# A change to a kernel

A Trainium2 kernel in Tile for eight cores. Each change is traced through the code before it is run; then its result is given, and at the end why.

## The inputs

From the reference program:

~~~python
kernel_name = 'mk_seq_preln_d1_jaxref_r4_3f6865'
~~~

The reference program's inputs, by name, type and shape, before any split over the cores:

~~~text
L0_attn_x: bfloat16 [8, 1024, 256]
L0_attn_Wq: bfloat16 [256, 256]
L0_attn_bq: bfloat16 [256]
L0_attn_Wk: bfloat16 [256, 256]
L0_attn_bk: bfloat16 [256]
L0_attn_Wv: bfloat16 [256, 256]
L0_attn_bv: bfloat16 [256]
L0_attn_Wo: bfloat16 [256, 256]
L0_attn_bo: bfloat16 [256]
L0_attn_dp_w1: bfloat16 [256, 128]
L0_attn_dp_b1: bfloat16 [128]
L0_attn_ln_g: bfloat16 [128]
L0_attn_ln_b: bfloat16 [128]
L0_attn_dp_w2: bfloat16 [128, 1]
L0_attn_dp_b2: bfloat16 [1]
L0_attn_g_w1: bfloat16 [1, 16]
L0_attn_g_b1: bfloat16 [16]
L0_attn_g_w2: bfloat16 [16, 1]
L0_attn_g_b2: bfloat16 [1]
L0_ffn_gate_w: bfloat16 [8, 256]
L0_ffn_gate_bias: bfloat16 [8]
L0_ffn_w1: bfloat16 [8, 128, 256]
L0_ffn_w2: bfloat16 [8, 256, 128]
L0_ffn_w3: bfloat16 [8, 128, 256]
L0_ffn_shared_gate_w: bfloat16 [256, 256]
L0_ffn_shared_up_w: bfloat16 [256, 256]
L0_ffn_shared_down_w: bfloat16 [256, 256]
~~~

## The kernel

This version passes the check below.

~~~python
import concourse.bass as bass
import concourse.tile as tile
from concourse import mybir
from concourse.kernels.custom_comms.mesh import tile_mesh_allgather_device
from concourse.masks import make_identity
BF = mybir.dt.bfloat16
HF = mybir.dt.float16
F32 = mybir.dt.float32
ACTF = mybir.ActivationFunctionType
ALU = mybir.AluOpType
AX = mybir.AxisListType
S = 1024
E = 256
NB = 8
H = 16
EPS = 1e-5
SHIFT = 24.0
GROUPS = [list(range(8))]
def input_shard_spec():
    w = ("core_a", "core_b", "hbm")
    return {
        "L0_attn_x": (w, None, None),
        "L0_ffn_w1": (w, None, None),
        "L0_ffn_w2": (w, None, None),
        "L0_ffn_w3": (w, None, None),
        "L0_ffn_shared_gate_w": (w, None),
        "L0_ffn_shared_up_w": (w, None),
        "L0_ffn_shared_down_w": (w, None),
    }
CHUNKS = [(0, 2), (2, 2), (4, 2), (6, 1), (7, 1)]
LAG = 2
def kernel(tc, ins, outs):
    nc = tc.nc
    out = outs[0]
    a = {k[len("L0_attn_"):]: v[:] for k, v in ins.items() if k.startswith("L0_attn_")}
    f = {k[len("L0_ffn_"):]: v[:] for k, v in ins.items() if k.startswith("L0_ffn_")}
    V, G, A, T = nc.vector, nc.gpsimd, nc.scalar, nc.tensor
    with (
        tc.sbuf_pool(name="const", bufs=1) as cp,
        tc.sbuf_pool(name="big", bufs=1) as bp,
        tc.sbuf_pool(name="work", bufs=2) as wp,
        tc.sbuf_pool(name="pp", bufs=18) as ppool,
        tc.tile_pool(name="dr", bufs=2, space=bass.MemoryType.DRAM) as drp,
        tc.psum_pool(name="ps_s", bufs=2) as ps_s,
        tc.psum_pool(name="ps_o", bufs=1) as ps_o,
        tc.psum_pool(name="ps_f", bufs=2) as ps_f,
        tc.psum_pool(name="ps_a", bufs=1) as ps_a,
    ):
        def pf(shape, dt=F32):
            return ps_f.tile(shape, dt, name="pf", tag="pf")
        def pa(shape, dt=F32):
            return ps_a.tile(shape, dt, name="pa", tag="pa")
        x_sb = bp.tile([128, NB, E], BF, name="x_sb")
        xr = a["x"][0].rearrange("(b p) e -> p b e", p=128)
        def load(eng, name, shape, src):
            t = cp.tile(shape, BF, name=name)
            eng.dma_start(out=t[:], in_=src)
            return t
        def bcast(eng, name, n, src):
            t = cp.tile([128, n], BF, name=name)
            eng.dma_start(out=t[:], in_=src.partition_broadcast(128))
            return t
        SY, AC = nc.sync, nc.scalar
        SY.dma_start(out=x_sb[:, 0:2, :], in_=xr[:, 0:2, :])
        wk = load(AC, "wk", [128, 2, E], a["Wk"].rearrange("(k p) d -> p k d", p=128))
        bk = load(SY, "bk", [128, 2], a["bk"].rearrange("(c p) -> p c", p=128))
        wq = load(SY, "wq", [128, 2, E], a["Wq"].rearrange("(k p) d -> p k d", p=128))
        AC.dma_start(out=x_sb[:, 2:8, :], in_=xr[:, 2:8, :])
        bq = load(SY, "bq", [128, 2], a["bq"].rearrange("(c p) -> p c", p=128))
        wvh = cp.tile([128, 2, 384], BF, name="wvh")
        AC.dma_start(out=wvh[:, :, 256:384], in_=a["dp_w1"].rearrange("(k p) d -> p k d", p=128))
        SY.dma_start(out=wvh[:, :, 0:256], in_=a["Wv"].rearrange("(k p) d -> p k d", p=128))
        bvh = cp.tile([128, 384], BF, name="bvh")
        AC.dma_start(out=bvh[:, 256:384], in_=a["dp_b1"].partition_broadcast(128))
        SY.dma_start(out=bvh[:, 0:256], in_=a["bv"].partition_broadcast(128))
        w1n = load(SY, "w1n", [128, E], f["w1"][0])
        w3n = load(SY, "w3n", [128, E], f["w3"][0])
        w2n = load(SY, "w2n", [128, 2, 128], f["w2"][0].rearrange("(j p) f -> p j f", p=128))
        shn = cp.tile([96, E], BF, name="shn")
        for i, n_ in enumerate(("shared_gate_w", "shared_up_w", "shared_down_w")):
            SY.dma_start(out=shn[32 * i:32 * i + 32, :], in_=f[n_])
        gv = cp.tile([128, 3], BF, name="gv")
        SY.dma_start(out=gv[:, 0:1], in_=a["ln_g"].rearrange("(p o) -> p o", o=1))
        SY.dma_start(out=gv[:, 1:2], in_=a["ln_b"].rearrange("(p o) -> p o", o=1))
        SY.dma_start(out=gv[:, 2:3], in_=a["dp_w2"])
        dpb2 = bcast(SY, "dpb2", 1, a["dp_b2"])
        gw1 = bcast(SY, "gw1", 16, a["g_w1"].rearrange("o h -> (o h)"))
        gb1 = bcast(SY, "gb1", 16, a["g_b1"])
        gw2 = bcast(SY, "gw2", 16, a["g_w2"].rearrange("h o -> (h o)"))
        gb2 = bcast(SY, "gb2", 1, a["g_b2"])
        wo = load(SY, "wo", [128, 2, E], a["Wo"].rearrange("(k p) d -> p k d", p=128))
        bo = bcast(SY, "bo", E, a["bo"])
        gbias = bcast(SY, "gbias", 8, f["gate_bias"])
        gwn = load(SY, "gwn", [8, E], f["gate_w"])
        mhalf = cp.tile([128, 8], F32, name="mhalf")
        G.memset(mhalf[:], -0.5)
        ident = cp.tile([128, 128], BF, name="ident")
        make_identity(nc, ident[:])
        identh = cp.tile([128, 128], HF, name="identh")
        G.tensor_copy(identh[:], ident[:])
        nshift = cp.tile([128, 1], F32, name="nshift")
        G.memset(nshift[:], -SHIFT)
        hm8 = cp.tile([128, 8], HF, name="hm8")
        G.memset(hm8[:], 1.0)
        G.affine_select(out=hm8[:], in_=hm8[:], pattern=[[-16, 8]], compare_op=ALU.is_ge, fill=0.0, base=0, channel_multiplier=1)
        G.affine_select(out=hm8[:], in_=hm8[:], pattern=[[16, 8]], compare_op=ALU.is_ge, fill=0.0, base=15, channel_multiplier=-1)
        hm = cp.tile([128, 8, 256], HF, name="hm")
        bkf = cp.tile([128, 2], F32, name="bkf")
        gvf = cp.tile([128, 2], F32, name="gvf")
        def rstd_of(var, n, name):
            r = wp.tile([128, n], F32, name=name)
            ve = wp.tile([128, n], F32, name=name + "e")
            V.tensor_scalar(ve[:], var, EPS, None, ALU.add)
            G.tensor_tensor(r[:], ve[:], mhalf[:, 0:n], ALU.pow)
            return r
        xnT = bp.tile([128, 2, S], HF, name="xnT")
        kT = bp.tile([128, 2, S], HF, name="kT")
        qm = [bp.tile([128, 8, S], HF, name=f"qm{c}") for c in range(2)]
        def ln_stats(u0, nu):
            nb = 2 * nu
            mv = wp.tile([128, nb, 2], F32, name=f"mv{nu}", bufs=1)
            sts = []
            for bi in range(nb):
                st = wp.tile([128, 6], F32, name="st", bufs=6)
                V.bn_stats(out=st[:], in_=x_sb[:, 2 * u0 + bi, :])
                sts.append(st)
            for bi in range(nb):
                V.bn_aggr(out=mv[:, bi, :], in_=sts[bi][:])
            return mv, rstd_of(mv[:, :, 1], nb, f"rs{nu}")
        def ln_norm(u, mv, rs, i0):
            xn = wp.tile([128, 2, E], HF, name="xn", bufs=3)
            for bi in range(2):
                i = i0 + bi
                V.tensor_scalar(xn[:, bi, :], x_sb[:, 2 * u + bi, :], mv[:, i, 0:1], rs[:, i:i + 1], ALU.subtract, ALU.mult)
            pt = pf([128, 2, 256], HF)
            for j in range(2):
                for bi in range(2):
                    T.transpose(pt[:, j, bi * 128:(bi + 1) * 128], xn[:, bi, j * 128:(j + 1) * 128], identh[:])
            return pt
        def ln_evict(u, pt, on_act):
            dst = xnT[:, :, u * 256:(u + 1) * 256]
            if on_act:
                A.copy(dst, pt[:])
            else:
                V.tensor_copy(dst, pt[:])
        def qk_unit(u, on_act):
            t0 = u * 256
            for w, bias, is_k in ((wk, bk, True), (wq, bq, False)):
                p = pf([128, 2, 256], F32)
                for c in range(2):
                    for k in range(2):
                        T.matmul(p[:, c, :], w[:, k, c * 128:(c + 1) * 128], xnT[:, k, t0:t0 + 256], start=(k == 0), stop=(k == 1))
                if is_k and on_act:
                    for c in range(2):
                        A.activation(kT[:, c, t0:t0 + 256], p[:, c, :], ACTF.Identity, bias=bkf[:, c:c + 1])
                elif is_k:
                    V.tensor_tensor(kT[:, :, t0:t0 + 256], p[:], bias[:, :, None].to_broadcast([128, 2, 256]), ALU.add)
                else:
                    q = wp.tile([128, 2, 256], HF, name="q")
                    V.tensor_tensor(q[:], p[:], bias[:, :, None].to_broadcast([128, 2, 256]), ALU.add)
                    for c in range(2):
                        V.tensor_tensor(qm[c][:, :, t0:t0 + 256], q[:, c, None, :].to_broadcast([128, 8, 256]), hm[:], ALU.mult)
        vp = bp.tile([128, NB, H, 17], HF, name="vp")
        gate = bp.tile([128, NB], F32, name="gate")
        hv = bp.tile([128, NB, 384], HF, name="hv")
        mvh = bp.tile([128, NB, 2], F32, name="mvh")
        def vh_block(b):
            p = pf([128, 384], F32)
            for k in range(2):
                T.matmul(p[:], xnT[:, k, b * 128:(b + 1) * 128], wvh[:, k, :], start=(k == 0), stop=(k == 1))
            V.tensor_tensor(hv[:, b, :], p[:], bvh[:], ALU.add)
        def h_stats(b):
            st = wp.tile([128, 6], F32, name="sth", bufs=4)
            V.bn_stats(out=st[:], in_=hv[:, b, 256:384])
            V.bn_aggr(out=mvh[:, b, :], in_=st[:])
        def gate_path(fill1, fill2):
            r = rstd_of(mvh[:, :, 1], 8, "rh")
            fill1()
            pt = pa([128, NB, 128], HF)
            for b in range(NB):
                hn = wp.tile([128, 128], HF, name="hn", bufs=3)
                V.tensor_scalar(hn[:], hv[:, b, 256:384], mvh[:, b, 0:1], r[:, b:b + 1], ALU.subtract, ALU.mult)
                T.transpose(pt[:, b, :], hn[:], identh[:])
            hg = wp.tile([128, NB, 128], HF, name="hg", bufs=1)
            A.activation(hg[:], pt[:], ACTF.Gelu, scale=gvf[:, 0:1], bias=gvf[:, 1:2])
            fill2()
            pd = pf([128, NB], F32)
            for b in range(NB):
                T.matmul(pd[:, b:b + 1], hg[:, b, :], gv[:, 2:3], start=True, stop=True)
            dr = wp.tile([128, NB], F32, name="dr", bufs=1)
            V.tensor_scalar(dr[:], pd[:], dpb2[:, 0:1], None, ALU.add)
            g1 = wp.tile([128, NB, 16], F32, name="g1", bufs=1)
            V.tensor_tensor(g1[:], dr[:, :, None].to_broadcast([128, NB, 16]), gw1[:, None, :].to_broadcast([128, NB, 16]), ALU.mult)
            V.tensor_tensor(g1[:], g1[:], gb1[:, None, :].to_broadcast([128, NB, 16]), ALU.add)
            g2 = wp.tile([128, NB, 16], F32, name="g2", bufs=1)
            A.activation(g2[:], g1[:], ACTF.Gelu)
            V.tensor_tensor(g2[:], g2[:], gw2[:, None, :].to_broadcast([128, NB, 16]), ALU.mult)
            g3 = wp.tile([128, NB], F32, name="g3", bufs=1)
            V.tensor_reduce(g3[:], g2[:], AX.X, ALU.add)
            V.tensor_scalar(g3[:], g3[:], gb2[:, 0:1], None, ALU.add)
            A.activation(gate[:], g3[:], ACTF.Tanh)
            for b in range(4):
                V.tensor_scalar(vp[:, b, :, 0:16], hv[:, b, 0:256].rearrange("p (h d) -> p h d", d=16), gate[:, b:b + 1], None, ALU.mult)
            for b in range(4, 8):
                G.tensor_tensor(vp[:, b, :, 0:16], hv[:, b, 0:256].rearrange("p (h d) -> p h d", d=16),
                                gate[:, b:b + 1, None].to_broadcast([128, 16, 16]), ALU.mult)
        wmine = bp.tile([128, 960], BF, name="wmine")
        wall = bp.tile([128, 8, 960], BF, name="wall")
        gwT = bp.tile([128, 2, 8], BF, name="gwT")
        thr8 = cp.tile([128, 8, 8], F32, name="thr8")
        sel = cp.tile([8, 8, 128], HF, name="sel")
        def late_consts():
            G.memset(thr8[:], 0.0)
            G.affine_select(out=thr8[:], in_=thr8[:], pattern=[[-1, 8], [1, 8]], compare_op=ALU.is_ge, fill=-1e-37, base=0, channel_multiplier=0)
            G.memset(sel[:], 1.0)
            G.affine_select(out=sel[:], in_=sel[:], pattern=[[-1, 8], [0, 128]], compare_op=ALU.is_equal, fill=0.0, base=0, channel_multiplier=1)
        wsh = bp.tile([128, 2, 2, 256], BF, name="wsh")
        def weight_prep():
            p = pa([128, 960], BF)
            for i, s_ in enumerate([w1n[:, 0:128], w1n[:, 128:256], w3n[:, 0:128], w3n[:, 128:256], w2n[:, 0, :], w2n[:, 1, :]]):
                T.transpose(p[:, i * 128:(i + 1) * 128], s_, ident[:])
            for j in range(2):
                T.transpose(p[:, 768 + j * 96:768 + (j + 1) * 96], shn[:, j * 128:(j + 1) * 128], ident[0:96, 0:96])
            A.copy(wmine[:], p[:])
            tile_mesh_allgather_device(tc, wall[:], wmine[:], "R p f -> S p R f", replica_groups=GROUPS)
        def weight_tail():
            for j in range(2):
                for i in range(2):
                    o = 768 + j * 96 + i * 32
                    G.tensor_copy(wsh[:, i, j, :].rearrange("p (r f) -> p r f", f=32), wall[:, :, o:o + 32])
            p2 = pa([128, 2, 8], BF)
            for j in range(2):
                T.transpose(p2[:, j, :], gwn[:, j * 128:(j + 1) * 128], ident[0:8, 0:8])
            V.tensor_copy(gwT[:], p2[:])
        def up_w(e, which, j):
            if e < 8:
                o = which * 256 + j * 128
                return wall[:, e, o:o + 128]
            k = e - 8
            return wsh[:, which, j, k * 128:(k + 1) * 128]
        def down_w(e):
            if e < 8:
                return wall[:, e, 512:768]
            o = 768 + (e - 8) * 96 + 64
            return wall[:, :, o:o + 32]
        x2 = bp.tile([128, NB, E], F32, name="x2")
        oT = bp.tile([128, 2, S], HF, name="oT")
        fin = bp.tile([128, NB, E], BF, name="fin")
        def tiles_of(ci):
            qb0, nqb = CHUNKS[ci]
            for c in range(2):
                for kb in range(qb0 + nqb):
                    skip = max(0, kb - qb0)
                    w = (nqb - skip) * 128
                    per = 1024 // w
                    for h0 in range(0, 8, per):
                        yield (ci, c, kb, skip, w, list(range(h0, h0 + per)))
        def qk_exp(t):
            ci, c, kb, skip, w, hs = t
            qb0, nqb = CHUNKS[ci]
            qs = (qb0 + skip) * 128
            n = len(hs)
            s = ps_s.tile([128, n, w], F32, name="s", tag="s")
            per = 512 // w
            for h0 in range(0, n, per):
                T.matmul(s[:, h0:h0 + per, :], kT[:, c, kb * 128:(kb + 1) * 128],
                         qm[c][:, hs[h0]:hs[h0] + per, qs:qs + w], start=True, stop=True)
            p = ppool.tile([128, n, w], BF, name="p", tag="p")
            A.activation(p[:], s[:], ACTF.Exp, bias=nshift[:], scale=0.25)
            if kb >= qb0:
                G.affine_select(out=p[:, :, 0:128], in_=p[:, :, 0:128], pattern=[[0, n], [1, 128]],
                                compare_op=ALU.is_ge, fill=0.0, base=0, channel_multiplier=-1)
            return p
        obs = {}
        def pv(t, p):
            ci, c, kb, skip, w, hs = t
            qb0, nqb = CHUNKS[ci]
            first = (ci, c) not in obs
            if first:
                obs[(ci, c)] = ps_o.tile([128, nqb, 8, 17], F32, name="ob", tag="ob")
            ob = obs[(ci, c)]
            for hi, h in enumerate(hs):
                for qi in range(nqb - skip):
                    qb = qi + skip
                    T.matmul(ob[:, qb, h, :], p[:, hi, qi * 128:(qi + 1) * 128], vp[:, kb, c * 8 + h, :],
                             start=first, stop=(kb == qb0 + qb), skip_group_check=True)
                    first = False
            if kb == qb0 + nqb - 1 and hs[-1] == 7:
                rc = wp.tile([128, nqb, 8], F32, name="rc")
                V.reciprocal(rc[:], ob[:, :, :, 16])
                on = wp.tile([128, nqb, 8, 16], HF, name="on")
                V.tensor_tensor(on[:], ob[:, :, :, 0:16], rc[:, :, :, None].to_broadcast([128, nqb, 8, 16]), ALU.mult)
                pt = pa([128, nqb * 128], HF)
                for qb in range(nqb):
                    T.transpose(pt[:, qb * 128:(qb + 1) * 128], on[:, qb].rearrange("p h d -> p (h d)"), identh[:])
                V.tensor_copy(oT[:, c, qb0 * 128:(qb0 + nqb) * 128], pt[:])
                return c == 1
            return False
        def post(ci):
            qb0, nqb = CHUNKS[ci]
            n = nqb * 128
            tail = ci == len(CHUNKS) - 1
            mv = wp.tile([128, nqb, 2], F32, name="mv2")
            for qb in range(nqb):
                b = qb0 + qb
                p = pa([128, E], F32)
                for c in range(2):
                    T.matmul(p[:], oT[:, c, b * 128:(b + 1) * 128], wo[:, c, :], start=(c == 0), stop=(c == 1))
                V.tensor_tensor(x2[:, b, :], p[:], x2[:, b, :], ALU.add)
                st = wp.tile([128, 6], F32, name="st2", bufs=4)
                V.bn_stats(out=st[:], in_=x2[:, b, :])
                V.bn_aggr(out=mv[:, qb, :], in_=st[:])
                yield
            rs = rstd_of(mv[:, :, 1], nqb, "rs2")
            yn = wp.tile([128, nqb, E], HF, name="yn")
            for qb in range(nqb):
                V.tensor_scalar(yn[:, qb, :], x2[:, qb0 + qb, :], mv[:, qb, 0:1], rs[:, qb:qb + 1], ALU.subtract, ALU.mult)
            pt = pa([128, 2, n], HF)
            for j in range(2):
                for qb in range(nqb):
                    T.transpose(pt[:, j, qb * 128:(qb + 1) * 128], yn[:, qb, j * 128:(j + 1) * 128], identh[:])
            yT = wp.tile([128, 2, n], HF, name="yT")
            V.tensor_copy(yT[:], pt[:])
            yield
            pl = pa([128, nqb, 8], F32)
            for qb in range(nqb):
                for j in range(2):
                    T.matmul(pl[:, qb, :], yT[:, j, qb * 128:(qb + 1) * 128], gwT[:, j, :], start=(j == 0), stop=(j == 1))
            sg = wp.tile([128, nqb, 8], F32, name="sg")
            A.activation(sg[:], pl[:], ACTF.Tanh, scale=0.5)
            V.tensor_scalar(sg[:], sg[:], 0.5, 0.5, ALU.mult, ALU.add)
            sc = wp.tile([128, nqb, 8], F32, name="sc")
            V.tensor_tensor(sc[:], sg[:], gbias[:, None, :].to_broadcast([128, nqb, 8]), ALU.add)
            sc4 = sc[:].rearrange("p b (g k) -> p b g k", k=2)
            gs = wp.tile([128, nqb, 4], F32, name="gs")
            V.tensor_tensor(gs[:], sc4[:, :, :, 0], sc4[:, :, :, 1], ALU.add)
            def rank(v, m, nm):
                d = wp.tile([128, nqb, m, m], F32, name=nm + "d")
                V.tensor_tensor(d[:], v[:, :, None, :].to_broadcast([128, nqb, m, m]), v[:, :, :, None].to_broadcast([128, nqb, m, m]), ALU.subtract)
                V.tensor_tensor(d[:], d[:], thr8[:, None, 0:m, 0:m].to_broadcast([128, nqb, m, m]), ALU.is_gt)
                r = wp.tile([128, nqb, m], F32, name=nm + "r")
                V.tensor_reduce(r[:], d[:], AX.X, ALU.add)
                return r
            gr = rank(gs[:], 4, "gr")
            yield
            tmp = wp.tile([128, nqb, 4, 2], F32, name="tmpv")
            V.scalar_tensor_tensor(tmp[:], gr[:, :, :, None].to_broadcast([128, nqb, 4, 2]), 1.5, sc4, ALU.is_lt, ALU.mult)
            er = rank(tmp[:].rearrange("p b g k -> p b (g k)"), 8, "er")
            yield
            ws = wp.tile([128, nqb, 8], F32, name="ws")
            V.scalar_tensor_tensor(ws[:], er[:], 1.5, sg[:], ALU.is_lt, ALU.mult)
            den = wp.tile([128, nqb], F32, name="den")
            V.tensor_reduce(den[:], ws[:], AX.X, ALU.add)
            V.tensor_scalar(den[:], den[:], 1e-20, None, ALU.add)
            V.reciprocal(den[:], den[:])
            ew = wp.tile([128, nqb, 8], HF, name="ew")
            V.scalar_tensor_tensor(ew[:], ws[:], 1.25, den[:, :, None].to_broadcast([128, nqb, 8]), ALU.mult, ALU.mult)
            pe = pa([8, n], HF)
            for qb in range(nqb):
                T.transpose(pe[:, qb * 128:(qb + 1) * 128], ew[:, qb, :], identh[:])
            ewT = wp.tile([8, n], HF, name="ewT")
            V.tensor_copy(ewT[:], pe[:])
            if not tail:
                ewd = drp.tile([8, n], HF, name="ewd")
                SY.dma_start(out=ewd[:], in_=ewT[:])
                ewb = wp.tile([128, 8, n], HF, name="ewb")
                SY.dma_start(out=ewb[:], in_=ewd[:].rearrange("e t -> (e t)").partition_broadcast(128).rearrange("p (e t) -> p e t", e=8))
            yield
            u = wp.tile([128, 10, n], BF, name="u")
            if tail:
                groups = [(8, 2), (0, 4), (4, 4)]
            else:
                g = 256 // n
                groups = [(e0, g) for e0 in [8, 9][::g] + list(range(0, 8, g))]
            for e0, g in groups:
                if tail:
                    pp_ = ps_s.tile([128, 2, g, n], F32, name="s", tag="s")
                else:
                    pp_ = pf([128, 2, g, n], F32)
                for ee in range(g):
                    for which in range(2):
                        for j in range(2):
                            T.matmul(pp_[:, which, ee, :], up_w(e0 + ee, which, j), yT[:, j, :], start=(j == 0), stop=(j == 1))
                th = wp.tile([128, g, n], HF, name="tht" if tail else "th", tag="tht" if tail else "th", bufs=2 if tail else 3)
                A.activation(th[:], pp_[:, 0], ACTF.Tanh, scale=0.5)
                v1 = wp.tile([128, g, n], F32, name="v1t" if tail else "v1", tag="v1t" if tail else "v1", bufs=2 if tail else 4)
                V.scalar_tensor_tensor(v1[:], th[:], 1.0, pp_[:, 0], ALU.add, ALU.mult)
                if e0 >= 8:
                    V.scalar_tensor_tensor(u[:, e0:e0 + g, :], v1[:], 0.5, pp_[:, 1], ALU.mult, ALU.mult)
                else:
                    V.tensor_tensor(v1[:], v1[:], pp_[:, 1], ALU.mult)
                    if tail:
                        eb = pf([128, g, n], F32)
                        for ee in range(g):
                            T.matmul(eb[:, ee, :], sel[:, e0 + ee, :], ewT[:], start=True, stop=True)
                        V.tensor_tensor(u[:, e0:e0 + g, :], v1[:], eb[:], ALU.mult)
                    else:
                        G.tensor_tensor(u[:, e0:e0 + g, :], v1[:], ewb[:, e0:e0 + g, :], ALU.mult)
                yield
            py = pa([128, nqb, E], F32) if tail else pf([128, nqb, E], F32)
            for qb in range(nqb):
                for k in [8, 9] + list(range(8)):
                    T.matmul(py[:, qb, :], u[:, k, qb * 128:(qb + 1) * 128], down_w(k), start=(k == 8), stop=(k == 7))
            V.tensor_tensor(fin[:, qb0:qb0 + nqb, :], py[:], x2[:, qb0:qb0 + nqb, :], ALU.add)
            yield
            every = wp.tile([128, 8, nqb * E], BF, name="every", bufs=2)
            mine = fin[:, qb0:qb0 + nqb, :].rearrange("p b e -> p (b e)")
            tile_mesh_allgather_device(tc, every[:], mine, "R p f -> S p R f", replica_groups=GROUPS)
            for qb in range(nqb):
                t0 = (qb0 + qb) * 128
                SY.dma_start(out=out[:, t0:t0 + 128, :].rearrange("r p e -> p r e"),
                             in_=every[:, :, qb * E:(qb + 1) * E])
            yield
        V.tensor_copy(bkf[:], bk[:])
        PRO = {mybir.EngineType.DVE, mybir.EngineType.Pool}
        aux = []
        pend = []
        def pull(k):
            while k > 0 and aux:
                try:
                    next(aux[0])
                    k -= 1
                except StopIteration:
                    aux.pop(0)
        def flush(limit):
            while len(pend) > limit:
                t, p = pend.pop(0)
                if pv(t, p):
                    aux.append(post(t[0]))
        with tc.manual_schedule(engines=PRO):
            mv0, rs0 = ln_stats(0, 1)
            V.tensor_copy(bkf[:], bk[:])
            V.tensor_copy(hm[:], hm8[:, :, None].to_broadcast([128, 8, 256]))
            pt0 = ln_norm(0, mv0, rs0, 0)
            ln_evict(0, pt0, True)
            G.memset(vp[:, :, :, 16:17], 1.0)
            mv3, rs3 = ln_stats(1, 3)
            qk_unit(0, True)
            pt1 = ln_norm(1, mv3, rs3, 0)
            for t in tiles_of(0):
                pend.append((t, qk_exp(t)))
            ln_evict(1, pt1, False)
            weight_prep()
            pt2 = ln_norm(2, mv3, rs3, 2)
            qk_unit(1, False)
            ln_evict(2, pt2, False)
            pt3 = ln_norm(3, mv3, rs3, 4)
            ln_evict(3, pt3, False)
            for b in range(NB):
                vh_block(b)
                if b > 0:
                    h_stats(b - 1)
            h_stats(NB - 1)
            V.tensor_copy(gvf[:], gv[:, 0:2])
            gate_path(lambda: qk_unit(2, False), lambda: qk_unit(3, False))
            weight_tail()
            late_consts()
            for b in range(NB):
                G.tensor_tensor(x2[:, b, :], x_sb[:, b, :], bo[:], ALU.add)
        steps = [2 + 5 + 10 + 4, 21, 21, 14]
        for ci in range(1, len(CHUNKS)):
            ts = list(tiles_of(ci))
            rate = steps[ci - 1] / (len(ts) - 5)
            acc = 0.0
            for t in ts:
                pend.append((t, qk_exp(t)))
                flush(LAG)
                acc += rate
                pull(int(acc))
                acc -= int(acc)
        flush(0)
        pull(10 ** 6)
~~~

## The check

Each version is built for the chip and then run in the instruction-level simulator with its race detector on. The run must end, and the outputs must be finite and agree with the reference within bounds. A version can fail by a data race, a semaphore race, a deadlock, NaN or inf, wrong values, a read of memory that it has not written, or a refusal by the build. The simulator fills memory that was never written with NaN and refuses most reads of bytes that still belong to an earlier tile. Tile gives a tile its slot at its first write; tiles of one tag take their slots in the order in which the code first writes them, while other ready work may be reordered; a deadlock over slots is found when the kernel is built.

## Change 1, to the kernel above

~~~diff
--- before.py
+++ after.py
@@ -39,7 +39,7 @@
         tc.sbuf_pool(name="const", bufs=1) as cp,
         tc.sbuf_pool(name="big", bufs=1) as bp,
         tc.sbuf_pool(name="work", bufs=2) as wp,
-        tc.sbuf_pool(name="pp", bufs=18) as ppool,
+        tc.sbuf_pool(name="pp", bufs=19) as ppool,
         tc.tile_pool(name="dr", bufs=2, space=bass.MemoryType.DRAM) as drp,
         tc.psum_pool(name="ps_s", bufs=2) as ps_s,
         tc.psum_pool(name="ps_o", bufs=1) as ps_o,
@@ -89,26 +89,30 @@
         gw2 = bcast(SY, "gw2", 16, a["g_w2"].rearrange("h o -> (h o)"))
         gb2 = bcast(SY, "gb2", 1, a["g_b2"])
         wo = load(SY, "wo", [128, 2, E], a["Wo"].rearrange("(k p) d -> p k d", p=128))
-        bo = bcast(SY, "bo", E, a["bo"])
+        bo = load(SY, "bo", [1, E], a["bo"].rearrange("(o e) -> o e", o=1))
         gbias = bcast(SY, "gbias", 8, f["gate_bias"])
         gwn = load(SY, "gwn", [8, E], f["gate_w"])
         mhalf = cp.tile([128, 8], F32, name="mhalf")
-        G.memset(mhalf[:], -0.5)
         ident = cp.tile([128, 128], BF, name="ident")
-        make_identity(nc, ident[:])
         identh = cp.tile([128, 128], HF, name="identh")
-        G.tensor_copy(identh[:], ident[:])
         nshift = cp.tile([128, 1], F32, name="nshift")
-        G.memset(nshift[:], -SHIFT)
         hm8 = cp.tile([128, 8], HF, name="hm8")
-        G.memset(hm8[:], 1.0)
-        G.affine_select(out=hm8[:], in_=hm8[:], pattern=[[-16, 8]], compare_op=ALU.is_ge, fill=0.0, base=0, channel_multiplier=1)
-        G.affine_select(out=hm8[:], in_=hm8[:], pattern=[[16, 8]], compare_op=ALU.is_ge, fill=0.0, base=15, channel_multiplier=-1)
         hm = cp.tile([128, 8, 256], HF, name="hm")
+        ones = cp.tile([1, 128], BF, name="ones")
         bkf = cp.tile([128, 2], F32, name="bkf")
         gvf = cp.tile([128, 2], F32, name="gvf")
+        def consts():
+            G.memset(mhalf[:], -0.5)
+            G.memset(nshift[:], -SHIFT)
+            G.memset(ones[:], 1.0)
+            G.memset(hm8[:], 1.0)
+            G.affine_select(out=hm8[:], in_=hm8[:], pattern=[[-16, 8]], compare_op=ALU.is_ge, fill=0.0, base=0, channel_multiplier=1)
+            G.affine_select(out=hm8[:], in_=hm8[:], pattern=[[16, 8]], compare_op=ALU.is_ge, fill=0.0, base=15, channel_multiplier=-1)
+            make_identity(nc, ident[:])
+            V.tensor_copy(identh[:], ident[:])
+            V.tensor_copy(hm[:], hm8[:, :, None].to_broadcast([128, 8, 256]))
         def rstd_of(var, n, name):
-            r = wp.tile([128, n], F32, name=name)
+            r = wp.tile([128, n], F32, name=name, bufs=4)
             ve = wp.tile([128, n], F32, name=name + "e")
             V.tensor_scalar(ve[:], var, EPS, None, ALU.add)
             G.tensor_tensor(r[:], ve[:], mhalf[:, 0:n], ALU.pow)
@@ -118,7 +122,7 @@
         qm = [bp.tile([128, 8, S], HF, name=f"qm{c}") for c in range(2)]
         def ln_stats(u0, nu):
             nb = 2 * nu
-            mv = wp.tile([128, nb, 2], F32, name=f"mv{nu}", bufs=1)
+            mv = wp.tile([128, nb, 2], F32, name=f"mv{nu}", bufs=4)
             sts = []
             for bi in range(nb):
                 st = wp.tile([128, 6], F32, name="st", bufs=6)
@@ -143,23 +147,21 @@
                 A.copy(dst, pt[:])
             else:
                 V.tensor_copy(dst, pt[:])
-        def qk_unit(u, on_act):
-            t0 = u * 256
-            for w, bias, is_k in ((wk, bk, True), (wq, bq, False)):
-                p = pf([128, 2, 256], F32)
-                for c in range(2):
-                    for k in range(2):
-                        T.matmul(p[:, c, :], w[:, k, c * 128:(c + 1) * 128], xnT[:, k, t0:t0 + 256], start=(k == 0), stop=(k == 1))
-                if is_k and on_act:
-                    for c in range(2):
-                        A.activation(kT[:, c, t0:t0 + 256], p[:, c, :], ACTF.Identity, bias=bkf[:, c:c + 1])
-                elif is_k:
-                    V.tensor_tensor(kT[:, :, t0:t0 + 256], p[:], bias[:, :, None].to_broadcast([128, 2, 256]), ALU.add)
-                else:
-                    q = wp.tile([128, 2, 256], HF, name="q")
-                    V.tensor_tensor(q[:], p[:], bias[:, :, None].to_broadcast([128, 2, 256]), ALU.add)
-                    for c in range(2):
-                        V.tensor_tensor(qm[c][:, :, t0:t0 + 256], q[:, c, None, :].to_broadcast([128, 8, 256]), hm[:], ALU.mult)
+        def qk_mm(u, w):
+            p = pf([128, 2, 256], F32)
+            for c in range(2):
+                for k in range(2):
+                    T.matmul(p[:, c, :], w[:, k, c * 128:(c + 1) * 128], xnT[:, k, u * 256:(u + 1) * 256], start=(k == 0), stop=(k == 1))
+            return p
+        def k_evict(u, p):
+            for c in range(2):
+                A.activation(kT[:, c, u * 256:(u + 1) * 256], p[:, c, :], ACTF.Identity, bias=bkf[:, c:c + 1])
+        def q_evict(u, p):
+            q = wp.tile([128, 2, 256], HF, name="q", bufs=3)
+            V.tensor_tensor(q[:], p[:], bq[:, :, None].to_broadcast([128, 2, 256]), ALU.add)
+            return q
+        def q_mask(u, q, c, eng):
+            eng.tensor_tensor(qm[c][:, :, u * 256:(u + 1) * 256], q[:, c, None, :].to_broadcast([128, 8, 256]), hm[:], ALU.mult)
         vp = bp.tile([128, NB, H, 17], HF, name="vp")
         gate = bp.tile([128, NB], F32, name="gate")
         hv = bp.tile([128, NB, 384], HF, name="hv")
@@ -173,9 +175,10 @@
             st = wp.tile([128, 6], F32, name="sth", bufs=4)
             V.bn_stats(out=st[:], in_=hv[:, b, 256:384])
             V.bn_aggr(out=mvh[:, b, :], in_=st[:])
-        def gate_path(fill1, fill2):
-            r = rstd_of(mvh[:, :, 1], 8, "rh")
-            fill1()
+        def gate_a():
+            return rstd_of(mvh[:, :, 1], 8, "rh")
+        def gate_b(r):
+            V.tensor_copy(gvf[:], gv[:, 0:2])
             pt = pa([128, NB, 128], HF)
             for b in range(NB):
                 hn = wp.tile([128, 128], HF, name="hn", bufs=3)
@@ -183,8 +186,9 @@
                 T.transpose(pt[:, b, :], hn[:], identh[:])
             hg = wp.tile([128, NB, 128], HF, name="hg", bufs=1)
             A.activation(hg[:], pt[:], ACTF.Gelu, scale=gvf[:, 0:1], bias=gvf[:, 1:2])
-            fill2()
-            pd = pf([128, NB], F32)
+            return hg
+        def gate_c(hg):
+            pd = pa([128, NB], F32)
             for b in range(NB):
                 T.matmul(pd[:, b:b + 1], hg[:, b, :], gv[:, 2:3], start=True, stop=True)
             dr = wp.tile([128, NB], F32, name="dr", bufs=1)
@@ -221,6 +225,8 @@
                 T.transpose(p[:, i * 128:(i + 1) * 128], s_, ident[:])
             for j in range(2):
                 T.transpose(p[:, 768 + j * 96:768 + (j + 1) * 96], shn[:, j * 128:(j + 1) * 128], ident[0:96, 0:96])
+            return p
+        def weight_send(p):
             A.copy(wmine[:], p[:])
             tile_mesh_allgather_device(tc, wall[:], wmine[:], "R p f -> S p R f", replica_groups=GROUPS)
         def weight_tail():
@@ -304,9 +310,10 @@
             for qb in range(nqb):
                 b = qb0 + qb
                 p = pa([128, E], F32)
+                T.matmul(p[:], ones[:], bo[:], start=True, stop=False)
                 for c in range(2):
-                    T.matmul(p[:], oT[:, c, b * 128:(b + 1) * 128], wo[:, c, :], start=(c == 0), stop=(c == 1))
-                V.tensor_tensor(x2[:, b, :], p[:], x2[:, b, :], ALU.add)
+                    T.matmul(p[:], oT[:, c, b * 128:(b + 1) * 128], wo[:, c, :], start=False, stop=(c == 1))
+                V.tensor_tensor(x2[:, b, :], p[:], x_sb[:, b, :], ALU.add)
                 st = wp.tile([128, 6], F32, name="st2", bufs=4)
                 V.bn_stats(out=st[:], in_=x2[:, b, :])
                 V.bn_aggr(out=mv[:, qb, :], in_=st[:])
@@ -412,7 +419,7 @@
                              in_=every[:, :, qb * E:(qb + 1) * E])
             yield
         V.tensor_copy(bkf[:], bk[:])
-        PRO = {mybir.EngineType.DVE, mybir.EngineType.Pool}
+        PRO = {mybir.EngineType.DVE, mybir.EngineType.Pool, mybir.EngineType.Activation, mybir.EngineType.PE}
         aux = []
         pend = []
         def pull(k):
@@ -427,40 +434,82 @@
                 t, p = pend.pop(0)
                 if pv(t, p):
                     aux.append(post(t[0]))
+        early = [t for ci in range(2) for t in tiles_of(ci)][:18]
+        def ex(k=1):
+            for _ in range(k):
+                if early:
+                    t = early.pop(0)
+                    pend.append((t, qk_exp(t)))
         with tc.manual_schedule(engines=PRO):
+            consts()
             mv0, rs0 = ln_stats(0, 1)
             V.tensor_copy(bkf[:], bk[:])
-            V.tensor_copy(hm[:], hm8[:, :, None].to_broadcast([128, 8, 256]))
             pt0 = ln_norm(0, mv0, rs0, 0)
             ln_evict(0, pt0, True)
+            mvs = {1: ln_stats(1, 1)}
+            pk = qk_mm(0, wk)
+            k_evict(0, pk)
+            pq = qk_mm(0, wq)
+            q = q_evict(0, pq)
+            q_mask(0, q, 0, V)
+            pt1 = ln_norm(1, *mvs[1], 0)
+            ex(1)
+            q_mask(0, q, 1, V)
             G.memset(vp[:, :, :, 16:17], 1.0)
-            mv3, rs3 = ln_stats(1, 3)
-            qk_unit(0, True)
-            pt1 = ln_norm(1, mv3, rs3, 0)
-            for t in tiles_of(0):
-                pend.append((t, qk_exp(t)))
             ln_evict(1, pt1, False)
-            weight_prep()
-            pt2 = ln_norm(2, mv3, rs3, 2)
-            qk_unit(1, False)
+            wp_ = weight_prep()
+            ex(1)
+            pk = qk_mm(1, wk)
+            k_evict(1, pk)
+            ex(1)
+            weight_send(wp_)
+            pq = qk_mm(1, wq)
+            q = q_evict(1, pq)
+            ex(1)
+            q_mask(1, q, 0, V)
+            mvs[2] = ln_stats(2, 1)
+            q_mask(1, q, 1, V)
+            mvs[3] = ln_stats(3, 1)
+            pt2 = ln_norm(2, *mvs[2], 0)
+            ex(1)
+            pt3 = ln_norm(3, *mvs[3], 0)
+            ex(1)
             ln_evict(2, pt2, False)
-            pt3 = ln_norm(3, mv3, rs3, 4)
             ln_evict(3, pt3, False)
             for b in range(NB):
                 vh_block(b)
                 if b > 0:
                     h_stats(b - 1)
+                ex(1)
             h_stats(NB - 1)
-            V.tensor_copy(gvf[:], gv[:, 0:2])
-            gate_path(lambda: qk_unit(2, False), lambda: qk_unit(3, False))
+            r = gate_a()
+            pk = qk_mm(2, wk)
+            k_evict(2, pk)
+            pq = qk_mm(2, wq)
+            q2 = q_evict(2, pq)
+            q_mask(2, q2, 0, V)
+            hg = gate_b(r)
+            ex(2)
+            pk = qk_mm(3, wk)
+            k_evict(3, pk)
+            pq = qk_mm(3, wq)
+            q3 = q_evict(3, pq)
+            q_mask(3, q3, 0, V)
+            gate_c(hg)
+            ex(2)
+            q_mask(2, q2, 1, G)
             weight_tail()
             late_consts()
-            for b in range(NB):
-                G.tensor_tensor(x2[:, b, :], x_sb[:, b, :], bo[:], ALU.add)
+            q_mask(3, q3, 1, G)
         steps = [2 + 5 + 10 + 4, 21, 21, 14]
         for ci in range(1, len(CHUNKS)):
             ts = list(tiles_of(ci))
-            rate = steps[ci - 1] / (len(ts) - 5)
+            if ci == 1:
+                ts = ts[12:]
+                while len(pend) > 6:
+                    flush(len(pend) - 1)
+                    pull(1)
+            rate = steps[ci - 1] / max(len(ts) - 5, 2)
             acc = 0.0
             for t in ts:
                 pend.append((t, qk_exp(t)))
~~~

### Trace

1. The diff, hunk by hunk:
 - pool `pp` goes from 18 to 19 slots.
 - `bo` becomes a `[1, E]` load. The constant fills move into `consts()`, with a new `ones` `[1,128]` BF; the `identh` copy moves from Pool to Vector.
 - `rstd_of` results get `bufs=4`; `mv1` gets `bufs=4`.
 - `qk_unit` splits into `qk_mm` (tag `pf`), `k_evict` (ACT), `q_evict` (`q`, 3 slots) and `q_mask` on a chosen engine.
 - `gate_path` splits into `gate_a/b/c`; `pd` moves from `pf` to `pa`. `weight_prep` splits off `weight_send`.
 - `post` adds the bias by a matmul and reads `x_sb` instead of a prefilled `x2`.
 - `PRO` gains Activation and PE. The prologue is reordered, with 18 early exp tiles; the main loop skips 12 tiles of chunk 1.

2. Tile counts. `tiles_of(0)`: for each c, kb 0 has w=256, per=4, so 2 tiles; kb 1 has skip 1, w=128, per=8, so 1. That makes 6. `tiles_of(1)`: kb 0, 1, 2 give 2 each and kb 3 gives 1, so 7 per c and 14 in all. `[:18]` takes 6+12, and `ts = ts[12:]` keeps the last 2. The `ex` calls: six singles before the vh loop, eight inside, then 2+2, total 18. `early` ends empty; no tile is skipped or doubled.

3. Is `p` short of slots? In the block `pend` grows to 18 and nothing frees until `pv`; 19 slots cover it. After the block, `flush(len(pend) - 1)` pops one per trip, 18 to 6 over 12 trips. The new tiles then wait only on slots whose `pv` is earlier in the code. No cycle there.

4. Operands of the early tiles. Tile 1 (c=0, kb 0) reads `kT[:,0,0:128]` and `qm[0][..,0:256]`; `k_evict(0, pk)` and `q_mask(0, q, 0, V)` precede it. Tile 4 (first with c=1) is at the fourth `ex`, after `q_mask(0, q, 1, V)`. Tile 7 (chunk 1, qs=256, kb 0) is in the vh loop at b=0, after `k_evict(1)` and both masks of unit 1. Tiles 14 to 18 read at most kb 3 of `kT` and queries 256 to 511, all written. Chunk 2 at c=1 reads `qm[1]` columns 512 up, written by `q_mask(2, q2, 1, G)` earlier in the code. No read precedes its writer.

5. Can the single `pa` slot lock now that PE and ACT follow program order? `wp_` is written by transposes and read by `A.copy(wmine[:], p[:])`. Between them stand only `pf` and `ps_s` users: `ex(1)`, `qk_mm(1, wk)`, `k_evict`, `ex(1)`. Then come `gate_b`'s `pt` (freed by the Gelu into `hg`), `pd` (freed by `dr`), and `p2`. Each release precedes the next first write in code, so program order itself is a valid run.

6. `pf`, two slots. `pt0` is evicted before `pk`. `pk` and `pq` are evicted before `pt1`; `pt1` is evicted before `qk_mm(1, wk)`. `pt2` and `pt3` are both live, and both are evicted before `vh_block(0)`. At most two are held. PSUM banks: 2×2 for `s`, 1 for `ob`, 2 for `pf`, 1 for `pa`, which is 8, as the Trainium skill on PSUM gives.

7. `q` slots: units 0, 1, 2, 3 over 3 slots. `q3` reuses unit 0's slot, last read by `q_mask(0, q, 1, V)` long before. `q2` and `q3` then live until the Pool masks, in different slots. `mv1` and `rs1` have four allocations over four slots; `rs1e` is dead after its `pow`. `ln_stats(2, 1)` reads `x_sb` blocks 4 and 5, and `ln_norm(2, *mvs[2], 0)` uses the same blocks with statistics 0 and 1. Indices agree.

8. The constants. Who writes `nshift`, `mhalf`, `ident`, `identh`, `hm`? `consts()`, the first call in the block; their readers come later in the code. `gvf` is copied at the top of `gate_b`, before the Gelu. `bkf` is copied before `k_evict(0)`.

9. The bias matmul: `ones` `[1,128]` and `bo` `[1,256]` contract over K=1 and give `bo[e]` on each of 128 rows, with `start=True, stop=False`. Two matmuls with `start=False` then add to the same 256 columns. The first clears the bits and sets them on those columns, so the rest add. `x2 = p + x_sb` equals the old sum. The only readers of `x2` are later in `post`, so the removed prefill leaves nothing unwritten.

10. Engine legality: `q_mask` on Pool reads `q` and `hm` and writes `qm`, all SBUF, so the PSUM ban is not touched. `k_evict` on ACT takes PSUM in and a `[128,1]` F32 bias. `q_evict` has one PSUM input.

11. Does SBUF fit? Growth is 2048 (`pp`) + 1024 (`q`) + 256 (`ones`) and small parts, so the sum is formed at 32-byte padding.
 - Big: x_sb, xnT, kT 12288; qm 32768; vp 4352; gate and mvh 96; hv 6144; wmine 1920; wall 15360; gwT 32; wsh 2048; x2 8192; oT, fin 8192. Sum 91392.
 - Const: 16064, with hm 4096, sel 2048 and ones 256.
 - `pp`: 19 × 2048 = 38912.
 - Work: every 16384, u 10240, ewb 8192, v1 and v1t 8192, th and tht 3584, xn and q 6144, yn and yT 4096, hg 2048, and the remainder 7424. Sum 66304.
 The total is 212672. The Trainium skill on SBUF puts the usable part at about 208 KiB, which leaves a few hundred bytes at most. It fits on the printed lines; any SBUF use inside `tile_mesh_allgather_device` is left out of the text.

12. The drain after the block. The sixth pop, (0, c=1, kb 1), returns True and appends `post(0)`. `pull(1)` then runs 7 steps of it; it needs `gwT`, `wall`, `wsh`, `thr8`, all written in the block. `rate = 21 / max(-3, 2)` = 10.5, positive, and the final `pull` drains what is left. Each `pa` or `pf` tile of `post` lives within one segment between yields, so interleaving with `pv` does not hold a slot.

13. Weighing: no missing writer, no slot cycle and no changed arithmetic was found. The riskiest new access is the long-held set of 18 `p` tiles, closed by `bufs=19` and the 18-item `early`. The tight point is the SBUF margin of a few hundred bytes at most. A pass is forecast, with a build refusal over space as the main remaining risk.

Verdict before the run: it passes the check (chance of passing: 79 in 100).

### Result

The version passed the check.

## Why change 1 passed

A near version deadlocked:

~~~text
concourse.bass_interp.DeadlockException: Deadlock detected!
Tile mv1_336 (needed by I-341, InstBNStatsAggregate from kernel.py::132) is waiting for a slot of tag 'mv1' (without tag= or offset=, a tile's tag is its name) of pool 'work' (bufs=1); all of that tag's slots are held by mv1_324.
If the tiles on a line above must be live at the same time, raise bufs= for their tag or give some of them another tag.
Core 0, ins I-342, InstBNStatsAggregate from kernel.py::132 deadlocked waiting for instruction I-341, InstBNStatsAggregate from kernel.py::132 to start in instruction I-342
[cut]
~~~

From that version to this one:

~~~diff
--- before.py
+++ after.py
@@ -113,5 +113,5 @@
             V.tensor_copy(hm[:], hm8[:, :, None].to_broadcast([128, 8, 256]))
         def rstd_of(var, n, name):
-            r = wp.tile([128, n], F32, name=name)
+            r = wp.tile([128, n], F32, name=name, bufs=4)
             ve = wp.tile([128, n], F32, name=name + "e")
             V.tensor_scalar(ve[:], var, EPS, None, ALU.add)
@@ -123,5 +123,5 @@
         def ln_stats(u0, nu):
             nb = 2 * nu
-            mv = wp.tile([128, nb, 2], F32, name=f"mv{nu}", bufs=1)
+            mv = wp.tile([128, nb, 2], F32, name=f"mv{nu}", bufs=4)
             sts = []
             for bi in range(nb):
~~~

The place that could most easily have broken is the `mv1` tag. The tag is the name, `f"mv{nu}"`. The earlier kernel called `ln_stats(0, 1)` and `ln_stats(1, 3)`, so `mv1` and `mv3` had one tile each and `bufs=1` was enough. This change calls `ln_stats` four times with `nu` equal to 1, so all four tiles share `mv1`.

Two of them must live together: `mvs[3] = ln_stats(3, 1)` stands before `pt2 = ln_norm(2, *mvs[2], 0)`, the last reader of the third tile. Vector is in `PRO`, so `tc.manual_schedule(engines=PRO)` keeps its code order. With one slot, the `bn_aggr` that first writes the fourth tile waits for a release that only a later Vector instruction can give.

The near version says this: `mv1_336`, needed by I-341, waits for a slot held by `mv1_324` with `bufs=1`, and I-342 waits for I-341 to start. That the pair is `mvs[3]` behind `mvs[2]` is likely, since the first two tiles are last read before the next one is written. `bufs=4` gives each of the four its own slot. The rule comes from the message and from the code order; the near version gave no program.

On a chip. No chip run of this version is shown, and a pass in the simulator leaves that open.

The trace in hindsight. The forecast was right. Step 7 decided it: "`mv1` and `rs1` have four allocations over four slots" closes the real risk, though it does not say that one slot would lock on Vector's order. Step 13 named the `p` tiles as the riskiest access, while the near version broke at `mv1`. The run settles step 11's open doubt, a sum of 212672 bytes that left out the allgather's own use: the build accepted the space. It also settles the slot orders of steps 3, 5, 6 and 12 for this version.

To carry over. When one `ln_stats` call over several units is split into calls that share a tag made from an argument, count the tiles of that tag and find any pair where the next first write precedes the last read of the earlier tile on an engine held to code order.
